# A change to a kernel

A Trainium2 kernel in raw Bass. Each change is traced through the code before it is run; then its result is given, and at the end why.

## The kernel

This version passes the check below. Lines that stand in the diff are not repeated here, as marked.

~~~python
import concourse.bass as bass
from concourse import mybir
from contextlib import ExitStack
def fsmn_ternary_layer(nc, x_in, W1_in, b1_in, W2_in, b2_in, mw_in, w_in, alpha_in, bias_in,
                       ident_in, tapsum_in, out):
    f32 = mybir.dt.float32
    f32r = mybir.dt.float32r
    ALU = mybir.AluOpType
    ACT = mybir.ActivationFunctionType
    AX = mybir.AxisListType
    B, S, D = x_in.shape
    TAPS = mw_in.shape[0] - 1
    P = 128
    KH = D // P
    TILES = B * S // P
    CH = 4
    N = CH * P
    CHUNKS = TILES // CH
    CPB = CHUNKS // B
    L = 32
    Q = P // L
    NB = S // L
    LAGS = (TAPS + L - 2) // L + 1
    LEAD = LAGS - 1
    G = KH * L
    GS = 4
    SLOTS = 4
    USES = G // GS // SLOTS
    RUN = LAGS * L
    WROW = P
# ... lines 31 to 36 stand in the diff
    taps_dram = nc.dram_tensor("padded_taps", [Q, G, WROW], f32, kind="Internal")
    ctx = ExitStack()
    with ctx:
        def sb(name, shape, dt=f32):
            return ctx.enter_context(nc.sbuf_tensor(name, shape, dt))
        def sem(name):
            return ctx.enter_context(nc.semaphore(name))
        x = sb("x", [P, TILES, D])
        p = sb("p", [P, G, B, LEAD + NB])
        runs = sb("runs", [P, G, RUN])
        T = [sb(f"T{s}", [P, GS, LAGS, Q, L]) for s in range(SLOTS)]
        y = sb("y", [P, G, B * NB])
        yT0 = p[:, 0:L, :, :].rearrange("p g b n -> p (g b n)")[:, 0:B * S]
        yT1 = [sb(f"yT1_{j}", [P, N]) for j in range(2)]
        xn = [sb(f"xn{j}", [P, CH, D]) for j in range(2)]
        hi = [[sb(f"hi{j}{h}", [P, N], f32r) for h in range(KH)] for j in range(2)]
        lo = [[sb(f"lo{j}{h}", [P, N], f32r) for h in range(KH)] for j in range(2)]
        ffn = [sb(f"ffn{u}", [P, 2 * D]) for u in range(2)]
        stats = [sb(f"stats{j}", [P, CH, 6]) for j in range(2)]
        meanvar = [sb(f"meanvar{j}", [P, CH, 2]) for j in range(2)]
        var = [sb(f"var{j}", [P, CH]) for j in range(2)]
        std = [sb(f"std{j}", [P, CH]) for j in range(2)]
        rinv = [sb(f"rinv{j}", [P, CH]) for j in range(2)]
        newt = [sb(f"newt{j}", [P, CH]) for j in range(2)]
        newt2 = [sb(f"newt2{j}", [P, CH]) for j in range(2)]
        rstd = [sb(f"rstd{j}", [P, CH]) for j in range(2)]
        shift = [sb(f"shift{j}", [P, CH]) for j in range(2)]
        ident = sb("ident", [P, P])
        ones = sb("ones", [P, P])
        tapsum = sb("tapsum", [TAPS + 2, C_ALL])
        mw = sb("mw", [TAPS + 2, D])
        W1 = sb("W1", [P, KH, D])
        W2 = sb("W2", [P, KH, D])
        W1h, W1l = sb("W1h", [P, KH, D], f32r), sb("W1l", [P, KH, D], f32r)
        W2h, W2l = sb("W2h", [P, KH, D], f32r), sb("W2l", [P, KH, D], f32r)
        w, tern = (ffn[u][:, :].rearrange("p (h d) -> p h d", h=KH) for u in range(2))
        wneg = yT1[0][:, :].rearrange("p (h d) -> p h d", h=KH)
        wabs = sb("wabs", [P, 1])
        warm = sb("warm", [P, 1])
        wT = sb("wT", [P, KH, D], f32r)
        delta = sb("delta", [P, 2])
        alpha = sb("alpha", [P, 1])
        biases = sb("biases", [P, 2, D])
        taps = sb("taps", [P, KH, C_ALL])
        wpad = sb("wpad", [P, KH, WROW])
        xsums = sb("xsums", [P, KH, CHUNKS])
        xsum = sb("xsum", [P, KH, B])
        total = sb("total", [P, KH, B])
        b1sum = sb("b1sum", [P, KH])
        const = sb("const", [P, KH, B])
        constT = sb("constT", [P, KH, B, P])
        tail = sb("tail", [P, KH, TAPS])
        biasrow = sb("biasrow", [P, D])
        rows = sb("rows", [P, B, D])
        edge = sb("edge", [TAPS, D])
        def bank(name):
            return ctx.enter_context(nc.psum_tensor(name, [P, N], f32))
        xT_ps = [bank(f"xT_ps{h}") for h in range(KH)]
# ... lines 95 to 102 stand in the diff
        taps_mm, taps_done, wpad_done, taps_stored = sem("taps_mm"), sem("taps_done"), sem("wpad_done"), sem("taps_stored")
        wabs_done, wsum_mm, delta_done, ndelta_done = sem("wabs_done"), sem("wsum_mm"), sem("delta_done"), sem("ndelta_done")
        wneg_done, tern_done, wT_mm, wT_done = sem("wneg_done"), sem("tern_done"), sem("wT_mm"), sem("wT_done")
        W1h_done, W1l_done, W2h_done, W2l_done = sem("W1h_done"), sem("W1l_done"), sem("W2h_done"), sem("W2l_done")
        runs_loaded = sem("runs_loaded")
        T_built = [sem(f"T_built{s}") for s in range(SLOTS)]
# ... lines 109 to 114 stand in the diff
        pT_mm = [sem(f"pT_mm{h}") for h in range(KH)]
        p_done = [sem(f"p_done{h}") for h in range(KH)]
        o_mm = [sem(f"o_mm{u}") for u in range(2)]
        o_taken = [sem(f"o_taken{u}") for u in range(2)]
        ffn_added = [sem(f"ffn_added{u}") for u in range(2)]
        xsum_done, total_mm, const_a, const_done = sem("xsum_done"), sem("total_mm"), sem("const_a"), sem("const_done")
        constT_done, tail_done, rows_mm, edge_mm = sem("constT_done"), sem("tail_done"), sem("rows_mm"), sem("edge_mm")
        biasrow_done, rows_done, edge_done, rows_added, edge_added = (
            sem("biasrow_done"), sem("rows_done"), sem("edge_done"), sem("rows_added"), sem("edge_added"))
        y_mm = [sem(f"y_mm{u}") for u in range(2)]
        y_done = [sem(f"y_done{u}") for u in range(2)]
        yT0_done, yT1_done = sem("yT0_done"), sem("yT1_done")
        yhi_done = [sem(f"yhi_done{h}") for h in range(KH)]
        ylo_done = [sem(f"ylo_done{h}") for h in range(KH)]
        out_done = [sem(f"out_done{u}") for u in range(2)]
# ... lines 130 to 135 stand in the diff
            engine.tensor_copy(T[s][rows_q, :, :, q, :],
                               runs[rows_q, ds(use * (SLOTS * GS) + s * GS, GS), :].rearrange("p g (l j) -> p g l j", j=L)
                               ).then_inc(T_built[s], 1)
        @block.sync
# ... lines 140 to 154 stand in the diff
                sp.dma_start(taps_dram[q, :, :].rearrange("(h r) x -> r h x", h=KH),
                             wpad[q * L:(q + 1) * L, :, :]).then_inc(taps_stored, 16)
            for k in range(CHUNKS // 2, CHUNKS // 2 + 2):
                load_x(k)
            sp.wait_ge(taps_stored, 16 * Q)
            for q in range(Q):
                sp.dma_start(runs[q * L:(q + 1) * L, :, :],
                             bass.AP(tensor=taps_dram, offset=q * G * WROW, ap=[[1, L], [WROW, G], [1, RUN]])
                             ).then_inc(runs_loaded, 16)
# ... lines 164 to 175 stand in the diff
            nc.gpsimd.memset(wpad[:, :, :], 0.0).then_inc(zeroed, 1)
# ... lines 177 to 200 stand in the diff
            pool.wait_ge(rows_added, 2 * CHUNKS)
            for b in range(B):
                at = x[0:TAPS, b * CPB * CH, :]
                if b:
                    pool.wait_ge(edge_added, b)
                nc.gpsimd.tensor_tensor(at, at, edge[:, :], ALU.add).then_inc(edge_added, 1)
            pool.wait_ge(edge_added, B)
            def y_low(k, j):
# ... lines 209 to 229 stand in the diff
                    act.wait_ge(xT_mm[h], k + 1)
                    if reused and h == 0:
                        act.wait_ge(o_mm[1], k - 1)
                    nc.scalar.activation(hi[j][h][:, :], xT_ps[h][:, :], ACT.Copy,
                                         accum_out=xsums[:, h, ds(k, 1)]).then_inc(hi_done[h], 1)
            def take_ffn(k):
                for u in range(2):
                    act.wait_ge(o_mm[u], k + 1)
                    act.wait_ge(ffn_added[u], k)
                    nc.scalar.activation(ffn[u][:, :], o_ps[u][:, :], ACT.Copy,
# ... lines 240 to 250 stand in the diff
            normalise(1, 1, False)
            act.wait_ge(wT_mm, 1)
            nc.scalar.activation(wT[:, :, :], y_ps[1][:, :].rearrange("p (h o) -> p h o", h=KH),
                                 ACT.Copy).then_inc(wT_done, 1)
# ... lines 255 to 261 stand in the diff
                    normalise(k + 2, j, True)
                take_ffn(k)
            for j in range(2):
                first_phase(j, j)
            with act.Fori(1, CHUNKS // 2 - 1) as i:
# ... lines 267 to 273 stand in the diff
                act.wait_ge(y_mm[s % 2], i * (SLOTS // 2) + s // 2 + 1)
                nc.scalar.activation(y[:, ds(i * (SLOTS * GS) + s * GS, GS), :],
                                     y_ps[s % 2][:, :].rearrange("p (g n) -> p g n", g=GS),
                                     ACT.Copy).then_inc(y_done[s % 2], 1)
            def y_high_first(k, j):
                act.wait_ge(o_mm[1], k + CHUNKS - 1)
                act.wait_ge(yT0_done, k + 1)
                nc.scalar.activation(hi[j][0][:, :], yT0[:, ds(k * N, N)], ACT.Copy).then_inc(yhi_done[0], 1)
            def y_high_second(k, j):
                act.wait_ge(yT1_done, k + 1)
                nc.scalar.activation(hi[j][1][:, :], yT1[j][:, :], ACT.Copy).then_inc(yhi_done[1], 1)
            with act.Fori(0, USES - 1) as i:
                for s in range(SLOTS):
# ... lines 287 to 297 stand in the diff
                    y_high_second(2 * i + j, j)
# ... lines 299 to 332 stand in the diff
                V.tensor_tensor(lo[j][h][:, :], xT_ps[h][:, :], hi[j][h][:, :].bitcast(f32),
                                ALU.subtract).then_inc(lo_done[h], 1)
            def to_filter_layout(k, h):
                dve.wait_ge(pT_mm[h], k + 1)
# ... lines 337 to 356 stand in the diff
            dve.wait_ge(taps_mm, 1)
            V.tensor_copy(wpad[:, :, L - 1:L - 1 + TAPS],
                          y_ps[0][:, 0:KH * C_ALL].rearrange("p (h c) -> p h c", h=KH)[:, :, 0:TAPS]).then_inc(wpad_done, 1)
            V.tensor_copy(taps[:, :, :], y_ps[0][:, 0:KH * C_ALL].rearrange("p (h c) -> p h c", h=KH)).then_inc(taps_done, 1)
            dve.wait_ge(wsum_mm, 1)
            V.tensor_scalar(delta[:, 0:1], y_ps[1][:, 0:1], THRESH, None, ALU.mult).then_inc(delta_done, 1)
            V.tensor_scalar(delta[:, 1:2], y_ps[1][:, 0:1], -THRESH, None, ALU.mult).then_inc(ndelta_done, 1)
            dve.wait_ge(ndelta_done, 1)
            V.tensor_scalar(wneg, w, delta[:, 1:2], None, ALU.is_lt).then_inc(wneg_done, 1)
            dve.wait_ge(wneg_done, 1)
            V.scalar_tensor_tensor(tern, w, delta[:, 0:1], wneg, ALU.is_gt, ALU.subtract).then_inc(tern_done, 1)
            def first_phase(k, j, more=2):
                if more >= 2:
# ... lines 370 to 382 stand in the diff
            for k in range(CHUNKS - 2):
                first_phase(k, k % 2)
            dve.wait_ge(runs_loaded, 16 * Q)
            dve.wait_ge(zeroed, 3 + SLOTS)
            def build_slot(s, i):
                for q in range(Q):
                    build_T(V, s, q, i)
            build_slot(0, 0)
            first_phase(CHUNKS - 2, 0, more=1)
            build_slot(1, 0)
            V.tensor_reduce(xsum[:, :, :], xsums[:, :, :].rearrange("p h (b k) -> p h b k", b=B),
                            axis=AX.X, op=ALU.add).then_inc(xsum_done, 1)
            first_phase(CHUNKS - 1, 1, more=0)
            V.tensor_tensor(b1sum[:, :], taps[:, :, C_B1], taps[:, :, C_SUM], ALU.mult).then_inc(const_a, 1)
            for h in range(KH):
                last = V.tensor_scalar(tail[:, h, :], taps[:, h, C_TAIL:C_TAIL + TAPS], taps[:, h, C_B1:C_B1 + 1], None, ALU.mult)
            last.then_inc(tail_done, 1)
            dve.wait_ge(total_mm, 1)
            for h in range(KH):
                V.scalar_tensor_tensor(total[:, h, :], taps[:, h, C_B1:C_B1 + 1].to_broadcast([P, B]), float(S),
                                       xT_ps[0][:, B * h:B * h + B], ALU.mult, ALU.add).then_inc(const_a, 1)
            dve.wait_ge(const_a, 1 + KH)
            for h in range(KH):
                V.tensor_scalar(const[:, h, :], total[:, h, :], taps[:, h, C_MW0:C_MW0 + 1], b1sum[:, h:h + 1],
                                ALU.mult, ALU.add).then_inc(const_done, 1)
            dve.wait_ge(const_done, KH)
            V.tensor_copy(constT[:, :, :, :], const[:, :, :].unsqueeze(3).to_broadcast([P, KH, B, P])).then_inc(constT_done, 1)
            dve.wait_ge(rows_mm, 1)
            dve.wait_ge(biasrow_done, 1)
            for b in range(B):
                last = V.tensor_tensor(rows[:, b, :], xT_ps[1][:, b * D:(b + 1) * D], biasrow[:, :], ALU.add)
            last.then_inc(rows_done, 1)
            dve.wait_ge(edge_mm, 1)
            V.tensor_copy(edge[:, :], pT_ps[0][0:TAPS, 0:D]).then_inc(edge_done, 1)
            def from_filter_layout(dst, k, h):
                src = y[:, h * L:(h + 1) * L, ds(k * (N // L), N // L)].rearrange("p r n -> p n r")
                return V.transpose(dst.rearrange("p (n i) -> p n i", i=L), src)
            for s in range(2, SLOTS):
                build_slot(s, 0)
            def rebuild_slot(i, s):
                dve.wait_ge(y_mm[s % 2], (i - 1) * (SLOTS // 2) + s // 2 + 1)
                build_slot(s, i)
            assert USES // KH + 1 == USES - 1
            with dve.Fori(1, USES - 1) as i:
                for s in range(SLOTS):
                    rebuild_slot(i, s)
            dve.wait_ge(W2h_done, 1)
            V.tensor_tensor(W2l[:, :, :], W2[:, :, :], W2h[:, :, :].bitcast(f32), ALU.subtract).then_inc(W2l_done, 1)
            for u in range(2):
                dve.wait_ge(y_done[u], G // GS // KH // 2)
            for s in range(SLOTS):
                rebuild_slot(USES - 1, s)
                for k in range(s * CHUNKS // SLOTS, (s + 1) * CHUNKS // SLOTS):
                    from_filter_layout(yT0[:, ds(k * N, N)], k, 0).then_inc(yT0_done, 1)
            for u in range(2):
                dve.wait_ge(y_done[u], G // GS // 2)
            def y_transposed(k, j):
                if k >= 2:
                    dve.wait_ge(ylo_done[1], k - 1)
                from_filter_layout(yT1[j][:, :], k, 1).then_inc(yT1_done, 1)
            def y_low(k, j):
                dve.wait_ge(yhi_done[1], k + 1)
                V.tensor_tensor(lo[j][1][:, :], yT1[j][:, :], hi[j][1][:, :].bitcast(f32),
                                ALU.subtract).then_inc(ylo_done[1], 1)
            def finish(k, u):
                dve.wait_ge(o_mm[u], k + CHUNKS + 1)
                at = x[:, chunk_tiles(k, 2 * u, 2), :]
                V.tensor_tensor(at, out_ps[k % 2][u][:, :].rearrange("p (t c) -> p t c", t=2), at,
                                ALU.add).then_inc(out_done[u], 1)
            for k in range(2):
                y_transposed(k, k)
                y_low(k, k)
# ... lines 455 to 472 stand in the diff
                        last = nc.tensor.transpose(xT_ps[h][:, t * P:(t + 1) * P], xn[j][:, t, h * P:(h + 1) * P], ident[:, :])
                    last.then_inc(xT_mm[h], 1)
            def project(k, j):
                for h in range(KH):
                    pe.wait_ge(p_done[h], k)
                    hs = slice(h * P, (h + 1) * P)
                    for d in range(KH):
                        if h == 0:
                            pe.wait_ge(hi_done[d], k + 1)
                        mm(pT_ps[h][:, :], W1h[:, d, hs], hi[j][d][:, :], start=(d == 0), stop=False)
                        mm(pT_ps[h][:, :], W1l[:, d, hs], hi[j][d][:, :], start=False, stop=False)
                    for d in range(KH):
                        if h == 0:
# ... lines 486 to 493 stand in the diff
                        for d in range(KH):
                            mm(o_ps[u][:, t * D:(t + 1) * D], hi[j][d][:, cols], wT[:, d, :], start=(d == 0), stop=False)
# ... lines 496 to 504 stand in the diff
            for h in range(KH):
                last = mm(y_ps[0][:, h * C_ALL:(h + 1) * C_ALL], mw[:, h * P:(h + 1) * P], tapsum[:, :], start=True, stop=True)
# ... lines 507 to 516 stand in the diff
            pe.wait_ge(tern_done, 1)
            for d in range(KH):
# ... lines 519 to 532 stand in the diff
                    last = mm(xT_ps[0][:, B * h:B * h + B], W1[:, d, h * P:(h + 1) * P], xsum[:, d, :],
                              start=(d == 0), stop=(d == KH - 1))
            last.then_inc(total_mm, 1)
            def filter_slot(i, s):
                pe.wait_ge(T_built[s], Q * (i + 1))
                pe.wait_ge(y_done[s % 2], i * (SLOTS // 2) + s // 2)
                for g in range(GS):
                    for lag in range(LAGS):
                        moving = p[:, ds(i * (SLOTS * GS) + s * GS + g, 1), :, LEAD - lag:LEAD - lag + NB]
                        last = mm(y_ps[s % 2][:, g * B * NB:(g + 1) * B * NB], T[s][:, g, lag, :, :].rearrange("p q j -> p (q j)"),
                                  moving.rearrange("p g b n -> p (g b) n"), start=(lag == 0), stop=(lag == LAGS - 1))
                last.then_inc(y_mm[s % 2], 1)
            for h in range(KH):
                pe.wait_ge(p_done[h], CHUNKS)
            pe.wait_ge(zeroed, 3 + SLOTS)
            filter_slot(0, 0)
            pe.wait_ge(W2_loaded, 16)
            pe.wait_ge(constT_done, 1)
            pe.wait_ge(tail_done, 1)
            for b in range(B):
                for h in range(KH):
                    last = mm(xT_ps[1][:, b * D:(b + 1) * D], constT[:, h, b, :], W2[:, h, :], start=(h == 0), stop=(h == KH - 1))
            last.then_inc(rows_mm, 1)
            for h in range(KH):
                last = mm(pT_ps[0][0:TAPS, 0:D], tail[:, h, :], W2[:, h, :], start=(h == 0), stop=(h == KH - 1))
            last.then_inc(edge_mm, 1)
            for s in range(1, SLOTS):
                filter_slot(0, s)
# ... lines 561 to 571 stand in the diff
                    for u in range(2):
                        if h == 0 and reused:
                            pe.wait_ge(out_done[u], k - 1)
                        for t in range(2):
                            cols = slice((2 * u + t) * P, (2 * u + t + 1) * P)
                            dst = out_ps[j][u][:, t * D:(t + 1) * D]
                            mm(dst, hi[j][h][:, cols], W2h[:, h, :], start=(h == 0 and t == 0), stop=False,
                               skip_group_check=True)
# ... lines 580 to 592 stand in the diff
    import numpy as np
    m = np.zeros((taps + 2, 2 * taps + 3), np.float32)
    for d in range(taps):
        m[1 + d, d] = 1
        m[0, d] = -1
        m[1 + d, taps:taps + d] = -1
        m[0, taps + d] = taps - 1 - d
    m[1:taps + 1, 2 * taps] = 1
    m[0, 2 * taps] = -taps
    m[0, 2 * taps + 1] = 1
    m[taps + 1, 2 * taps + 2] = 1
    return {"ident": np.eye(128, dtype=np.float32), "tapsum": m}
def kernel(**inputs):
    import numpy as np
    import concourse.bacc as bacc
    from concourse.bass_utils import run_bass_kernel_spmd
    nc = bacc.Bacc("TRN2", target_bir_lowering=False, num_devices=1)
    arrays, args = {}, []
    consts = _constants(inputs["L0_attn_memory_weights"].shape[0] - 1)
    for name, a in [(n, inputs[n]) for n in _INS] + list(consts.items()):
        a = np.ascontiguousarray(a)
        arrays[f"in_{name}_dram"] = a
        args.append(nc.dram_tensor(f"in_{name}_dram", a.shape, mybir.dt.from_np(a.dtype), kind="ExternalInput").ap())
    shape = inputs["L0_attn_input_data"].shape
    args.append(nc.dram_tensor("out_dram", shape, mybir.dt.float32, kind="ExternalOutput").ap())
    fsmn_ternary_layer(nc, *args)
    r = run_bass_kernel_spmd(nc, [arrays], core_ids=[0])
    return r.results[0]["out_dram"]
~~~

## The check

Each version is built for the chip and then run in the instruction-level simulator with its race detector on. The run must end, and the outputs must be finite and agree with the reference within bounds. A version can fail by a data race, a semaphore race, a deadlock, NaN or inf, wrong values, a read of memory that it has not written, or a refusal by the build. The simulator fills memory that was never written with NaN and refuses most reads of bytes that still belong to an earlier tile.

## Change 1, to the kernel above

~~~diff
--- before.py
+++ after.py
@@ -31,6 +31,7 @@
     assert L - 1 + RUN <= WROW
     C_TAPS, C_TAIL, C_SUM, C_MW0, C_B1, C_ALL = 0, TAPS, 2 * TAPS, 2 * TAPS + 1, 2 * TAPS + 2, 2 * TAPS + 3
     EPS = 1e-5
+    WARM = 16
     THRESH = 0.7 / (D * D)
     x_dram = x_in.rearrange("b (t p) c -> p (b t) c", p=P)
     out_dram = out.rearrange("b (t p) c -> p (b t) c", p=P)
@@ -95,8 +96,9 @@
         pT_ps = [bank(f"pT_ps{h}") for h in range(KH)]
         o_ps = [bank(f"o_ps{u}") for u in range(2)]
         y_ps = [bank(f"y_ps{u}") for u in range(2)]
-        out_ps = [o_ps, xT_ps]
+        out_ps = [xT_ps, o_ps]
         x_loaded = [sem(f"x_loaded{k}") for k in range(CHUNKS)]
+        x0_loaded = [sem(f"x0_loaded{u}") for u in range(2)]
         W1_loaded, ident_loaded, mw_loaded = sem("W1_loaded"), sem("ident_loaded"), sem("mw_loaded")
         w_loaded, W2_loaded, small_loaded = sem("w_loaded"), sem("W2_loaded"), sem("small_loaded")
         zeroed = sem("zeroed")
@@ -109,6 +111,7 @@
         stats_done, agg_done, var_done, std_done = sem("stats_done"), sem("agg_done"), sem("var_done"), sem("std_done")
         rinv_done, newt_done, newt2_done, rstd_done = sem("rinv_done"), sem("newt_done"), sem("newt2_done"), sem("rstd_done")
         shift_done, xn_done = sem("shift_done"), sem("xn_done")
+        xn0_done = [sem(f"xn0_done{e}") for e in range(2)]
         xT_mm = [sem(f"xT_mm{h}") for h in range(KH)]
         hi_done = [sem(f"hi_done{h}") for h in range(KH)]
         lo_done = [sem(f"lo_done{h}") for h in range(KH)]
@@ -130,6 +133,7 @@
         out_stored = sem("out_stored")
         ds = bass.ds
         chunk_tiles = lambda k, first=0, count=CH: ds(k * CH + first, count)
+        turn = lambda k: k + 2
         block = ctx.enter_context(nc.Block())
         def build_T(engine, s, q, use):
             rows_q = slice(q * L, (q + 1) * L)
@@ -140,15 +144,20 @@
         def _(sp):
             def load_x(k):
                 sp.dma_start(x[:, k * CH:(k + 1) * CH, :], x_dram[:, k * CH:(k + 1) * CH, :]).then_inc(x_loaded[k], 16)
-            load_x(0)
+            for u in range(2):
+                sp.dma_start(x[:, 2 * u:2 * u + 2, :], x_dram[:, 2 * u:2 * u + 2, :]).then_inc(x0_loaded[u], 16)
+            sp.dma_start(W1[:, :, :], W1_in.rearrange("(h p) c -> p h c", p=P)).then_inc(W1_loaded, 16)
             sp.dma_start(ident[:, :], ident_in).then_inc(ident_loaded, 16)
-            sp.dma_start(W1[:, :, :], W1_in.rearrange("(h p) c -> p h c", p=P)).then_inc(W1_loaded, 16)
             load_x(1)
             sp.dma_start(w, w_in.rearrange("(h p) d -> p h d", p=P)).then_inc(w_loaded, 16)
             sp.dma_start(mw[0:TAPS + 1, :], mw_in).then_inc(mw_loaded, 16)
             sp.dma_start(mw[TAPS + 1:TAPS + 2, :], b1_in.rearrange("(a c) -> a c", a=1)).then_inc(mw_loaded, 16)
             sp.dma_start(tapsum[:, :], tapsum_in).then_inc(mw_loaded, 16)
-            for k in range(2, CHUNKS // 2):
+            load_x(2)
+            sp.dma_start(alpha[:, :], alpha_in.partition_broadcast(P)).then_inc(small_loaded, 16)
+            sp.dma_start(biases[:, 0, :], b2_in.partition_broadcast(P)).then_inc(small_loaded, 16)
+            sp.dma_start(biases[:, 1, :], bias_in.partition_broadcast(P)).then_inc(small_loaded, 16)
+            for k in range(3, CHUNKS // 2):
                 load_x(k)
             sp.wait_ge(wpad_done, 1)
             for q in range(Q):
@@ -164,12 +173,18 @@
             for k in range(CHUNKS // 2 + 2, CHUNKS):
                 load_x(k)
             sp.dma_start(W2[:, :, :], W2_in.rearrange("(h p) c -> p h c", p=P)).then_inc(W2_loaded, 16)
-            with sp.Fori(0, CHUNKS) as k:
+            def store(k, u):
+                sp.wait_ge(out_done[u], k + 1)
+                sp.dma_start(out_dram[:, chunk_tiles(k, 2 * u, 2), :], x[:, chunk_tiles(k, 2 * u, 2), :]
+                             ).then_inc(out_stored, 16)
+            with sp.Fori(0, CHUNKS - 1) as k:
                 for u in range(2):
-                    sp.wait_ge(out_done[u], k + 1)
-                    sp.dma_start(out_dram[:, chunk_tiles(k, 2 * u, 2), :], x[:, chunk_tiles(k, 2 * u, 2), :]
-                                 ).then_inc(out_stored, 16)
-            sp.wait_ge(out_stored, 16 * 2 * CHUNKS)
+                    store(k, u)
+            store(CHUNKS - 1, 0)
+            for t in range(2):
+                sp.wait_ge(out_done[1], CHUNKS + t)
+                sp.dma_start(out_dram[:, TILES - 2 + t, :], x[:, TILES - 2 + t, :]).then_inc(out_stored, 16)
+            sp.wait_ge(out_stored, 16 * (2 * CHUNKS + 1))
         @block.gpsimd
         def _(pool):
             nc.gpsimd.memset(ones[:, :], 1.0).then_inc(zeroed, 1)
@@ -177,24 +192,23 @@
             for s in range(SLOTS):
                 nc.gpsimd.memset(T[s][:, :, :, :, :], 0.0).then_inc(zeroed, 1)
             nc.gpsimd.memset(p[:, :, :, 0:LEAD], 0.0).then_inc(zeroed, 1)
-            pool.dma_start(alpha[:, :], alpha_in.partition_broadcast(P)).then_inc(small_loaded, 16)
-            pool.dma_start(biases[:, 0, :], b2_in.partition_broadcast(P)).then_inc(small_loaded, 16)
-            pool.dma_start(biases[:, 1, :], bias_in.partition_broadcast(P)).then_inc(small_loaded, 16)
+            pool.wait_ge(W1h_done, 1)
+            nc.gpsimd.tensor_tensor(W1l[:, :, :], W1[:, :, :], W1h[:, :, :].bitcast(f32), ALU.subtract).then_inc(W1l_done, 1)
             pool.wait_ge(small_loaded, 16 * 3)
             nc.gpsimd.tensor_tensor(biasrow[:, :], biases[:, 0, :], biases[:, 1, :], ALU.add).then_inc(biasrow_done, 1)
-            with pool.Fori(0, CHUNKS) as k:
+            def add_ffn(k):
                 for u in range(2):
                     pool.wait_ge(o_taken[u], k + 1)
                     at = x[:, chunk_tiles(k, 2 * u, 2), :]
                     nc.gpsimd.tensor_tensor(at, at, ffn[u][:, :].rearrange("p (t c) -> p t c", t=2),
                                             ALU.add).then_inc(ffn_added[u], 1)
-            pool.wait_ge(ffn_added[1], CHUNKS)
-            pool.wait_ge(ffn_added[1], CHUNKS)
+            with pool.Fori(0, CHUNKS - 1) as k:
+                add_ffn(k)
             pool.wait_ge(rows_done, 1)
             for b in range(B):
                 with pool.Fori(0, 2 * CPB) as k:
                     at = x[:, ds(k * 2 + b * (2 * 2 * CPB), 2), :]
-                    pool.wait_ge(ffn_added[1], CHUNKS)
+                    pool.wait_ge(ffn_added[1], CHUNKS - 1)
                     nc.gpsimd.tensor_tensor(at, at, rows[:, b:b + 1, :].to_broadcast([P, 2, D]),
                                             ALU.add).then_inc(rows_added, 1)
             pool.wait_ge(edge_done, 1)
@@ -209,21 +223,26 @@
                 pool.wait_ge(yhi_done[0], k + 1)
                 nc.gpsimd.tensor_tensor(lo[j][0][:, :], yT0[:, ds(k * N, N)], hi[j][0][:, :].bitcast(f32),
                                         ALU.subtract).then_inc(ylo_done[0], 1)
-            with pool.Fori(0, CHUNKS // 2) as i:
+            for j in range(2):
+                y_low(j, j)
+            add_ffn(CHUNKS - 1)
+            with pool.Fori(1, CHUNKS // 2) as i:
                 for j in range(2):
                     y_low(2 * i + j, j)
         @block.scalar
         def _(act):
-            def root(k, j):
-                act.wait_ge(var_done, k + 1)
-                nc.scalar.activation(std[j][:, :], var[j][:, :], ACT.Sqrt).then_inc(std_done, 1)
+            def root(n, j, tiles=slice(0, CH)):
+                act.wait_ge(var_done, n)
+                nc.scalar.activation(std[j][:, tiles], var[j][:, tiles], ACT.Sqrt).then_inc(std_done, 1)
+            def normalise_tile(k, j, t):
+                return nc.scalar.activation(xn[j][:, t, :], x[:, k * CH + t, :], ACT.Identity,
+                                            bias=shift[j][:, t:t + 1], scale=rstd[j][:, t:t + 1])
             def normalise(k, j, reused):
-                act.wait_ge(shift_done, k + 1)
+                act.wait_ge(shift_done, turn(k))
                 if reused:
                     act.wait_ge(xT_mm[KH - 1], k - 1)
                 for t in range(CH):
-                    last = nc.scalar.activation(xn[j][:, t, :], x[:, k * CH + t, :], ACT.Identity,
-                                                bias=shift[j][:, t:t + 1], scale=rstd[j][:, t:t + 1])
+                    last = normalise_tile(k, j, t)
                 last.then_inc(xn_done, 1)
             def x_high(k, j, reused):
                 for h in range(KH):
@@ -240,11 +259,14 @@
                                          scale=alpha[:, 0:1]).then_inc(o_taken[u], 1)
             act.wait_ge(zeroed, 1)
             nc.scalar.activation(warm[:, :], ones[:, 0:1], ACT.Sqrt)
+            root(1, 0, slice(0, 2))
             act.wait_ge(W1_loaded, 16)
             nc.scalar.activation(W1h[:, :, :], W1[:, :, :], ACT.Copy).then_inc(W1h_done, 1)
-            root(0, 0)
-            normalise(0, 0, False)
-            root(1, 1)
+            root(2, 0, slice(2, CH))
+            act.wait_ge(shift_done, 1)
+            for t in range(2):
+                normalise_tile(0, 0, t).then_inc(xn0_done[0], 1)
+            root(turn(1), 1)
             act.wait_ge(w_loaded, 16)
             nc.scalar.activation(wneg, w, ACT.Abs, accum_out=wabs[:, 0:1]).then_inc(wabs_done, 1)
             x_high(0, 0, False)
@@ -255,7 +277,7 @@
             act.wait_ge(small_loaded, 16 * 3)
             def first_phase(k, j, more=2):
                 if more >= 2:
-                    root(k + 2, j)
+                    root(turn(k + 2), j)
                 if more >= 1:
                     x_high(k + 1, 1 - j, True)
                 if more >= 2:
@@ -267,7 +289,6 @@
                 for j in range(2):
                     first_phase(2 * i + j, j)
             first_phase(CHUNKS - 2, 0, more=1)
-            first_phase(CHUNKS - 1, 1, more=0)
             act.wait_ge(W2_loaded, 16)
             nc.scalar.activation(W2h[:, :, :], W2[:, :, :], ACT.Copy).then_inc(W2h_done, 1)
             def take_y(i, s):
@@ -287,11 +308,12 @@
                     take_y(i, s)
             for s in range(SLOTS - 1):
                 take_y(USES - 1, s)
-            for j in range(2):
-                y_high_first(j, j)
+            y_high_first(0, 0)
             take_y(USES - 1, SLOTS - 1)
-            for j in range(2):
-                y_high_second(j, j)
+            y_high_second(0, 0)
+            take_ffn(CHUNKS - 1)
+            y_high_first(1, 1)
+            y_high_second(1, 1)
             with act.Fori(1, CHUNKS // 2) as i:
                 for j in range(2):
                     y_high_first(2 * i + j, j)
@@ -299,34 +321,40 @@
         @block.vector
         def _(dve):
             V = nc.vector
+            def tile_statistics(k, j, tiles):
+                for t in tiles:
+                    last = V.bn_stats(stats[j][:, t, :], x[:, k * CH + t, :])
+                last.then_inc(stats_done, 1)
+            def aggregate(n, j, tiles):
+                dve.wait_ge(stats_done, n)
+                for t in tiles:
+                    last = V.bn_aggr(meanvar[j][:, t, :], stats[j][:, t, :])
+                last.then_inc(agg_done, 1)
+            def variance(n, j, tiles=slice(0, CH)):
+                dve.wait_ge(agg_done, n)
+                V.tensor_scalar(var[j][:, tiles], meanvar[j][:, tiles, 1], EPS, None, ALU.add).then_inc(var_done, 1)
             def statistics(k, j):
                 dve.wait_ge(x_loaded[k], 16)
-                for t in range(CH):
-                    last = V.bn_stats(stats[j][:, t, :], x[:, k * CH + t, :])
-                last.then_inc(stats_done, 1)
-                dve.wait_ge(stats_done, k + 1)
-                for t in range(CH):
-                    last = V.bn_aggr(meanvar[j][:, t, :], stats[j][:, t, :])
-                last.then_inc(agg_done, 1)
-                dve.wait_ge(agg_done, k + 1)
-                V.tensor_scalar(var[j][:, :], meanvar[j][:, :, 1], EPS, None, ALU.add).then_inc(var_done, 1)
-            def invert(k, j):
-                dve.wait_ge(std_done, k + 1)
-                V.reciprocal(rinv[j][:, :], std[j][:, :]).then_inc(rinv_done, 1)
-            def newton_a(k, j):
-                dve.wait_ge(rinv_done, k + 1)
-                V.scalar_tensor_tensor(newt[j][:, :], rinv[j][:, :], -0.5, rinv[j][:, :],
+                tile_statistics(k, j, range(CH))
+                aggregate(turn(k), j, range(CH))
+                variance(turn(k), j)
+            def invert(n, j, tiles=slice(0, CH)):
+                dve.wait_ge(std_done, n)
+                V.reciprocal(rinv[j][:, tiles], std[j][:, tiles]).then_inc(rinv_done, 1)
+            def newton_a(n, j, tiles=slice(0, CH)):
+                dve.wait_ge(rinv_done, n)
+                V.scalar_tensor_tensor(newt[j][:, tiles], rinv[j][:, tiles], -0.5, rinv[j][:, tiles],
                                        ALU.mult, ALU.mult).then_inc(newt_done, 1)
-            def newton_b(k, j):
-                dve.wait_ge(newt_done, k + 1)
-                V.tensor_tensor(newt2[j][:, :], newt[j][:, :], var[j][:, :], ALU.mult).then_inc(newt2_done, 1)
-            def newton_c(k, j):
-                dve.wait_ge(newt2_done, k + 1)
-                V.scalar_tensor_tensor(rstd[j][:, :], newt2[j][:, :], 1.5, rinv[j][:, :],
+            def newton_b(n, j, tiles=slice(0, CH)):
+                dve.wait_ge(newt_done, n)
+                V.tensor_tensor(newt2[j][:, tiles], newt[j][:, tiles], var[j][:, tiles], ALU.mult).then_inc(newt2_done, 1)
+            def newton_c(n, j, tiles=slice(0, CH)):
+                dve.wait_ge(newt2_done, n)
+                V.scalar_tensor_tensor(rstd[j][:, tiles], newt2[j][:, tiles], 1.5, rinv[j][:, tiles],
                                        ALU.add, ALU.mult).then_inc(rstd_done, 1)
-            def shifts(k, j):
-                dve.wait_ge(rstd_done, k + 1)
-                V.scalar_tensor_tensor(shift[j][:, :], meanvar[j][:, :, 0], -1.0, rstd[j][:, :],
+            def shifts(n, j, tiles=slice(0, CH)):
+                dve.wait_ge(rstd_done, n)
+                V.scalar_tensor_tensor(shift[j][:, tiles], meanvar[j][:, tiles, 0], -1.0, rstd[j][:, tiles],
                                        ALU.mult, ALU.mult).then_inc(shift_done, 1)
             def x_low(k, j, h):
                 dve.wait_ge(hi_done[h], k + 1)
@@ -337,20 +365,35 @@
                 dst = p[:, h * L:(h + 1) * L, ds(k // CPB, 1), ds((k % CPB) * (N // L) + LEAD, N // L)]
                 V.transpose(dst.rearrange("p r b n -> p (b n) r"),
                             pT_ps[h][:, :].rearrange("p (n i) -> p n i", i=L)[:, :, ::-1]).then_inc(p_done[h], 1)
-            statistics(0, 0)
-            invert(0, 0)
-            newton_a(0, 0)
-            newton_b(0, 0)
-            newton_c(0, 0)
-            shifts(0, 0)
+            a, b = slice(0, 2), slice(2, CH)
+            dve.wait_ge(x0_loaded[0], 16)
+            tile_statistics(0, 0, range(2))
+            aggregate(1, 0, range(2))
+            variance(1, 0, a)
+            dve.wait_ge(x0_loaded[1], 16)
+            tile_statistics(0, 0, range(2, CH))
+            invert(1, 0, a)
+            aggregate(2, 0, range(2, CH))
+            newton_a(1, 0, a)
+            variance(2, 0, b)
+            newton_b(1, 0, a)
+            newton_c(1, 0, a)
+            shifts(1, 0, a)
+            invert(2, 0, b)
+            newton_a(2, 0, b)
+            newton_b(2, 0, b)
+            newton_c(2, 0, b)
+            shifts(2, 0, b)
+            dve.wait_ge(shift_done, 2)
+            for t in range(2, CH):
+                V.tensor_scalar(xn[0][:, t, :], x[:, t, :], rstd[0][:, t:t + 1], shift[0][:, t:t + 1],
+                                ALU.mult, ALU.add).then_inc(xn0_done[1], 1)
             statistics(1, 1)
-            dve.wait_ge(W1h_done, 1)
-            V.tensor_tensor(W1l[:, :, :], W1[:, :, :], W1h[:, :, :].bitcast(f32), ALU.subtract).then_inc(W1l_done, 1)
-            invert(1, 1)
-            newton_a(1, 1)
-            newton_b(1, 1)
-            newton_c(1, 1)
-            shifts(1, 1)
+            invert(turn(1), 1)
+            newton_a(turn(1), 1)
+            newton_b(turn(1), 1)
+            newton_c(turn(1), 1)
+            shifts(turn(1), 1)
             x_low(0, 0, 0)
             x_low(0, 0, 1)
             dve.wait_ge(zeroed, 2)
@@ -370,13 +413,13 @@
                     statistics(k + 2, j)
                 to_filter_layout(k, 0)
                 if more >= 2:
-                    invert(k + 2, j)
+                    invert(turn(k + 2), j)
                 to_filter_layout(k, 1)
                 if more >= 2:
-                    newton_a(k + 2, j)
-                    newton_b(k + 2, j)
-                    newton_c(k + 2, j)
-                    shifts(k + 2, j)
+                    newton_a(turn(k + 2), j)
+                    newton_b(turn(k + 2), j)
+                    newton_c(turn(k + 2), j)
+                    shifts(turn(k + 2), j)
                 if more >= 1:
                     x_low(k + 1, 1 - j, 0)
                     x_low(k + 1, 1 - j, 1)
@@ -455,18 +498,25 @@
             y_transposed(2, 0)
             dve.wait_ge(rows_added, 2 * CHUNKS)
             dve.wait_ge(edge_added, B)
-            for k in range(CHUNKS):
+            for k in range(CHUNKS - 1):
                 finish(k, 0)
                 if k + 3 < CHUNKS:
                     y_transposed(k + 3, (k + 3) % 2)
                 finish(k, 1)
                 if k + 2 < CHUNKS:
                     y_low(k + 2, k % 2)
+            for u in range(2):
+                dve.wait_ge(ffn_added[u], CHUNKS)
+            finish(CHUNKS - 1, 0)
+            for t in range(2):
+                dve.wait_ge(o_mm[1], 2 * CHUNKS + t)
+                at = x[:, TILES - 2 + t, :]
+                V.tensor_tensor(at, out_ps[(CHUNKS - 1) % 2][1][:, t * D:(t + 1) * D], at, ALU.add).then_inc(out_done[1], 1)
         @block.tensor
         def _(pe):
             mm = nc.tensor.matmul
             def transposes(k, j):
-                pe.wait_ge(xn_done, k + 1)
+                pe.wait_ge(xn_done, k)
                 for h in range(KH):
                     pe.wait_ge(lo_done[h], k)
                     for t in range(CH):
@@ -486,8 +536,8 @@
                             pe.wait_ge(lo_done[d], k + 1)
                         last = mm(pT_ps[h][:, :], W1h[:, d, hs], lo[j][d][:, :], start=False, stop=(d == KH - 1))
                     last.then_inc(pT_mm[h], 1)
-            def feed_forward(k, j):
-                for u in range(2):
+            def feed_forward(k, j, pairs=range(2)):
+                for u in pairs:
                     pe.wait_ge(o_taken[u], k)
                     for t in range(2):
                         cols = slice((2 * u + t) * P, (2 * u + t + 1) * P)
@@ -496,9 +546,16 @@
                             last = mm(o_ps[u][:, t * D:(t + 1) * D], lo[j][d][:, cols], wT[:, d, :],
                                       start=False, stop=(d == KH - 1))
                     last.then_inc(o_mm[u], 1)
+            pe.wait_ge(zeroed, 1)
+            for _ in range(WARM):
+                mm(y_ps[1][:, 0:P], ones[:, :], ones[:, :], start=True, stop=True)
             pe.wait_ge(ident_loaded, 16)
-            transposes(0, 0)
-            pe.wait_ge(zeroed, 1)
+            for t in range(CH):
+                pe.wait_ge(xn0_done[t // 2], t % 2 + 1)
+                for h in range(KH):
+                    last = nc.tensor.transpose(xT_ps[h][:, t * P:(t + 1) * P], xn[0][:, t, h * P:(h + 1) * P], ident[:, :])
+                    if t == CH - 1:
+                        last.then_inc(xT_mm[h], 1)
             pe.wait_ge(wabs_done, 1)
             mm(y_ps[1][:, 0:1], ones[:, :], wabs[:, :], start=True, stop=True).then_inc(wsum_mm, 1)
             pe.wait_ge(mw_loaded, 16 * 3)
@@ -507,10 +564,9 @@
             last.then_inc(taps_mm, 1)
             pe.wait_ge(W1l_done, 1)
             pe.wait_ge(W1h_done, 1)
-            def first_phase(k, j, more=True):
+            def first_phase(k, j):
                 project(k, j)
-                if more:
-                    transposes(k + 1, 1 - j)
+                transposes(k + 1, 1 - j)
                 feed_forward(k, j)
             project(0, 0)
             transposes(1, 1)
@@ -519,14 +575,19 @@
                 for o in range(KH):
                     last = nc.tensor.transpose(y_ps[1][:, d * D + o * P:d * D + (o + 1) * P], tern[:, o, d * P:(d + 1) * P], ident[:, :])
             last.then_inc(wT_mm, 1)
+            project(1, 1)
             pe.wait_ge(wT_done, 1)
             feed_forward(0, 0)
-            first_phase(1, 1)
+            transposes(2, 0)
+            feed_forward(1, 1)
             with pe.Fori(1, CHUNKS // 2 - 1) as i:
                 for j in range(2):
                     first_phase(2 * i + j, j)
-            first_phase(CHUNKS - 2, 0)
-            first_phase(CHUNKS - 1, 1, more=False)
+            project(CHUNKS - 2, 0)
+            transposes(CHUNKS - 1, 1)
+            feed_forward(CHUNKS - 2, 0, [0])
+            project(CHUNKS - 1, 1)
+            feed_forward(CHUNKS - 2, 0, [1])
             pe.wait_ge(xsum_done, 1)
             for h in range(KH):
                 for d in range(KH):
@@ -561,11 +622,10 @@
             with pe.Fori(1, USES) as i:
                 for s in range(SLOTS):
                     filter_slot(i, s)
+            feed_forward(CHUNKS - 1, 1)
             pe.wait_ge(W2l_done, 1)
-            for u in range(2):
-                pe.wait_ge(o_taken[u], CHUNKS)
             pe.wait_ge(rows_done, 1)
-            def output(k, j, reused=True):
+            def output(k, j, reused=True, final=False):
                 for h in range(KH):
                     pe.wait_ge(yhi_done[h], k + 1)
                     pe.wait_ge(ylo_done[h], k + 1)
@@ -580,13 +640,19 @@
                             mm(dst, hi[j][h][:, cols], W2l[:, h, :], start=False, stop=False, skip_group_check=True)
                             last = mm(dst, lo[j][h][:, cols], W2h[:, h, :], start=False, stop=(h == KH - 1),
                                       skip_group_check=True)
+                            if final and h == KH - 1 and u == 1 and t == 0:
+                                last.then_inc(o_mm[u], 1)
                         if h == KH - 1:
                             last.then_inc(o_mm[u], 1)
-            for j in range(2):
-                output(j, j, False)
-            with pe.Fori(1, CHUNKS // 2) as i:
+            output(0, 0, reused=False)
+            for u in range(2):
+                pe.wait_ge(o_taken[u], CHUNKS)
+            output(1, 1, reused=False)
+            with pe.Fori(1, CHUNKS // 2 - 1) as i:
                 for j in range(2):
                     output(2 * i + j, j)
+            output(CHUNKS - 2, 0)
+            output(CHUNKS - 1, 1, final=True)
 _INS = ["L0_attn_input_data", "L0_attn_W1", "L0_attn_bias1", "L0_attn_W2", "L0_attn_bias2",
         "L0_attn_memory_weights", "L0_ffn_weight", "L0_ffn_alpha", "L0_ffn_bias"]
 def _constants(taps):
~~~

### Trace

1. Hunks in order.
- `WARM = 16`; `out_ps` becomes `[xT_ps, o_ps]`; new `x0_loaded`, `xn0_done`, `turn(k) = k + 2`.
- Sync: chunk 0 loads in two halves; the small loads move from Pool; the last store is split by tile.
- Pool: takes over `W1l`; `add_ffn(CHUNKS - 1)` moves behind `y_low(0,0)` and `y_low(1,1)`.
- Scalar: split `root`; tiles 0-1 of chunk 0 signal `xn0_done[0]`; `take_ffn(CHUNKS - 1)` moves behind `y_high_second(0, 0)`.
- Vector: chunk 0 statistics in halves; tiles 2-3 normalised here; the last `finish` is split by tile.
- Tensor: warm-up into `y_ps[1]`; per-tile first transposes; `project(1, 1)` earlier; `feed_forward(CHUNKS - 1, 1)` after the filter; `final` adds an `o_mm[1]` increment.

2. Sizes. The input shape is not printed. `w` is a `[P, 2*D]` buffer viewed as `[P, KH, D]`, so KH = 2 and D = 256. Then G = 64 and USES = 4, which meets `USES // KH + 1 == USES - 1`. `y_ps` viewed as GS groups of `B * NB` gives B·NB = 128, so B·S = 4096, TILES = 32, CHUNKS = 8. Semaphores grow by 4, and no buffer grows.

3. Statistics counters. Half a is count 1, half b is 2, chunk 1 is `turn(1)` = 3, chunk 7 is 9. Scalar increments `std_done` in the order 1, 2, 3, matching `invert(1)`, `invert(2)`, `invert(3)`. Can a wait be met by the wrong half? `aggregate(2)` waits `stats_done` 2, which only half b supplies. `root(2)` needs `variance(2)`, which follows `invert(1)` and needs only `root(1)`, so no cycle forms. `W1` is loaded without a wait, so the `W1_loaded` wait between the two roots is always met.

4. `xn`. Scalar writes tiles 0-1 after `shift_done` 1, and Vector writes tiles 2-3 after `shift_done` 2. Tensor waits `xn0_done[t // 2]` at 1, then 2. `xn_done` now starts at chunk 1, so `transposes(k)` waiting for k is right: chunk 7 gives 7. `normalise(2, 0, True)` overwrites `xn[0]` after `xT_mm[1]` ≥ 1, which fires on the last transpose at t = 3, h = 1. The fp32 pointer scalars are legal on Vector.

5. `y_ps[1]`. The warm-up follows `zeroed` 1 (`ones`). The `wsum` matmul has `start=True` and follows on Tensor. The Trainium skill, PSUM page, states that matmuls start and complete in program order. Vector reads the bank only after `wsum_mm`.

6. `W1l` on Pool. All operands are in SBUF, it waits `W1h_done`, and Tensor still waits `W1l_done`. `W1h_done` comes early on Scalar and needs nothing from Pool beyond `zeroed` 1. Whether the builder restricts an `f32r` output on Pool is not printed; Pool's `y_low` writes `lo[j][0]` with the same dtype and operand form. The small loads keep their count of 48, and the waits ask for the full total.

7. Early Tensor order. `project(1, 1)` needs `p_done` 1, `hi_done` 2 and `lo_done` 2. Scalar issues the `wT` copy after `wT_mm`, which Tensor raises before `project(1, 1)`. `x_high(1)` waits `o_mm[1]` ≥ 0, so `hi_done` 2 does not depend on `feed_forward(0, 0)`. `take_ffn(0)` then waits for `feed_forward(0, 0)`, which needs `project(1, 1)` ahead of it and `wT_done`. `normalise(2)` precedes `take_ffn(0)`, so `transposes(2, 0)` is fed. `x_high(2)` overwrites `hi[0]` after `o_mm[1]` ≥ 1, and `lo[0]` follows `hi_done`.

8. End of phase one. `feed_forward(6,[0])` waits `o_taken[0]` 6. `project(7)` needs `x_high(7)`, which waits `o_mm[1]` ≥ 6 from chunk 5 and precedes `take_ffn(6)`. `feed_forward(6,[1])` brings `o_mm[1]` to 7. `xsums` is still complete at `x_high(7)`.

9. Deferred chunk 7. Do `hi[1]` and `lo[1]` survive until `feed_forward(7, 1)`? `y_high_first(1, 1)` waits `o_mm[1]` ≥ 8 before writing `hi[1][0]`. `y_high_second(1,1)` follows it on Scalar, and both `y_low` follow the `yhi_done` waits. `y_high_first(0,0)` waits 7, the end of chunk 6's reads of `hi[0]`. `feed_forward(7)` waits `o_taken` 7, which comes from `take_ffn(6)`.

10. `ffn` and deadlock. `take_ffn(7)` waits `o_mm[u]` 8 and `ffn_added[u]` 7; Pool's loop gives 7. `feed_forward(7)` follows the last filter slot, whose `y_done` wait comes from `take_y` calls issued earlier on Scalar. Pool's `y_low(1,1)` needs `yhi_done[0]` 2, raised after `take_ffn(7)`, which needs nothing later from Pool. Pool reaches `y_low` after `rows_done`, raised early on Vector. Vector's `y_low(1,1)` waits on the same Scalar chain, which needs `yT0_done` and `yT1_done` 2 from Vector, both already issued.

11. `x` updates. Rows now wait `ffn_added[1]` 7. Does that cover `ffn_added[0]`? Both come from Pool on the same partitions, with u = 0 issued first; the earlier code waited on index 1 alone at 8. Chunk 7 receives rows before ffn, and `add_ffn(7)` follows the waits `rows_added` 16 and `edge_added` B. The add commutes up to rounding. Vector waits `ffn_added[u]` 8 before touching chunk 7.

12. Output banks. `output(0)` writes `xT_ps`. Vector last read `xT_ps[0]` for `total` and `xT_ps[1]` for `rows`; the `rows_done` wait follows both. `output(1)` writes `o_ps` after `o_taken` 8. Later chunks wait `out_done[u]` ≥ k − 1. `o_mm[u]` is 8 after the feed-forwards, so `finish(k)` at k + 9 matches: k = 0 gives 9, and `finish(7,0)` gives 16. `y_high_first(k)` at k + 7 is output k − 2: for k = 7 it is 14.

13. Final split. In `output(7, 1, final=True)` at h = 1, u = 1, `o_mm[1]` stands at 15. After t = 0 it becomes 16, and the next Tensor instructions are the three t = 1 matmuls into `o_ps[1][:, 256:512]`, with no wait between. Vector passes `dve.wait_ge(o_mm[1], 2 * CHUNKS + t)` at 16 and reads `o_ps[1][:, 0:256]`. `bank()` is 512 fp32, one 2 KiB bank, on all 128 partitions. Does anything order that read against those writes? `finish(7,0)` waits only `o_mm[0]` 16, which comes earlier, and Tensor does not wait on `out_done[1]` 8. The bytes are disjoint, but the Trainium skill, PSUM page, states that a Tensor write and a Vector read of one bank × quadrant collide even on disjoint columns, and that PSUM must be guarded by bank. This pair is unordered, a bank conflict.

14. Stores. `out_done[1]` reaches 8, then 9; the waits are 8 + t. There are 14 + 1 + 2 = 17 DMAs, and 16·17 matches the final wait.

15. Weighing. Counts, banks and cycles close everywhere except step 13. There the Vector read of tile 30's half of `o_ps[1]` has no order against the matmuls into the other half of the same bank, on any schedule. If the detector tracked bytes only, the version would pass. The check names bank conflicts among races, so the forecast is a data race in the last chunk.

Verdict before the run: it fails with a data race (chance of passing: 30 in 100).

### Result

The version failed with a data race.

~~~text
PsumBankConflict: PSUM bank conflict (core 0): DVE READ(o_ps1) and the earlier PE WRITE(o_ps1) both use PSUM bank 5, partitions 0-31, and nothing orders them: the earlier instruction is PE instruction #705 and engine DVE is only synchronized with PE instructions through #702.
Prior Instruction I-2116 :  PE Matmult out=[dt.float32@o_ps1_set+256:[[512, 128], [1, 256]]] in=[dt.float32r@W2h_set+256:[[512, 128], [1, 256]], dt.float32r@lo11_set+384:[[512, 128], [1, 128]]] start_tensor_calc=False stop_tensor_calc=True tile_size=(128, 128) tile_position=(0, 0)  update:S[o_mm1]++1
Current Instruction I-1126 : DVE TensorTensor wait:S[o_mm1]>=16 out=[dt.float32@x_set+7680:[[8192, 128], [1, 256]]] in=[dt.float32@o_ps1_set:[[512, 128], [1, 256]], dt.float32@x_set+7680:[[8192, 128], [1, 256]]] op=AluOpType.add  update:S[out_done1]++1
~~~

## Trying a fix

Step 13 found it: the message's PE #705 writes `o_ps1_set+256`, while DVE, synchronised only through #702, reads `o_ps_1` columns 0-255 in bank 5. The last two tiles need separate banks; `pT_ps[1]` is free since `p_done[1]` reached `CHUNKS`, and keeps the split.

~~~diff
--- before.py
+++ after.py
@@ -512,5 +512,5 @@
                 dve.wait_ge(o_mm[1], 2 * CHUNKS + t)
                 at = x[:, TILES - 2 + t, :]
-                V.tensor_tensor(at, out_ps[(CHUNKS - 1) % 2][1][:, t * D:(t + 1) * D], at, ALU.add).then_inc(out_done[1], 1)
+                V.tensor_tensor(at, (o_ps[1], pT_ps[1])[t][:, 0:D], at, ALU.add).then_inc(out_done[1], 1)
         @block.tensor
         def _(pe):
@@ -635,6 +635,7 @@
                         for t in range(2):
                             cols = slice((2 * u + t) * P, (2 * u + t + 1) * P)
-                            dst = out_ps[j][u][:, t * D:(t + 1) * D]
-                            mm(dst, hi[j][h][:, cols], W2h[:, h, :], start=(h == 0 and t == 0), stop=False,
+                            apart = final and u == 1 and t == 1
+                            dst = pT_ps[1][:, 0:D] if apart else out_ps[j][u][:, t * D:(t + 1) * D]
+                            mm(dst, hi[j][h][:, cols], W2h[:, h, :], start=(h == 0 and (t == 0 or apart)), stop=False,
                                skip_group_check=True)
                             mm(dst, hi[j][h][:, cols], W2l[:, h, :], start=False, stop=False, skip_group_check=True)
~~~

After `o_mm[1]` reaches 16, Tensor writes only `pT_ps[1]`, which Vector reads at 17, so no bank is shared. The new bank needs its own `start` at h = 0 to clear bits left by `project`, and the patch gives it. Counts and PSUM space stay as they were. The remaining risk is a fault hidden in the last tile or its store, which seems small. Chance of passing: 91 in 100.

The patched version passed the check.

The passing run confirms that `o_ps[1]` and `pT_ps[1]` keep the two tiles apart; the patched version was not run on a chip. The patch cures the fault and gives up nothing of the split. The text's `o_ps_1` is `o_ps1`, and separate banks are not a need: `dve.wait_ge(o_mm[1], 2 * CHUNKS + 1)` for both tiles would also order the pair, at the price of the early read.

## Why change 1 failed

The rule comes from the Trainium skill, PSUM page: two engines in one bank × quadrant collide even on disjoint columns. Before the change, `finish(CHUNKS - 1, 1)` waited for the single increment that followed both tiles' matmuls, so no matmul was left to write the bank.

A chip could be harmed too (not run): by that page an overlap raises `PSUM_COLLISION` and the reader mostly gets wrong data.

The trace in hindsight. Step 13 decided it and holds. One sentence is not borne out by the page: step 15 says that the check names bank conflicts among races, but the printed check lists a data race and does not mention banks; the message shows that a bank conflict counts as one. Step 15's doubt is settled: the detector tracks banks, not only bytes. Step 2 inferred unprinted shapes, and the row pitch 8192 and offset 7680 of `x` confirm 32 tiles of 256. Step 6 left the `f32r` output on Pool open; the build accepted it. Step 11 leaned partly on the earlier code's wait on index 1 alone; the patched version keeps that wait at `CHUNKS - 1` and passed.

To carry over. When a change adds an earlier semaphore increment so that a PSUM result is read in parts, check whether the matmuls after that increment still write the same bank × quadrant; disjoint columns give no protection.
